# A change to a kernel

A Trainium2 kernel in raw Bass. Each change is traced through the code before it is run; then its result is given, and at the end why.

## The inputs

The reference program's inputs, by name, type and shape:

~~~text
x: float32 [64, 256, 256]
ctx_768: float32 [64, 120, 192]
L0_xattn_Wq: float32 [256, 256]
L0_xattn_Wk: float32 [192, 256]
L0_xattn_Wv: float32 [192, 256]
L0_xattn_Wo: float32 [256, 256]
L0_xattn_bo: float32 [256]
L0_ffn_ln1_g: float32 [256]
L0_ffn_ln1_b: float32 [256]
L0_ffn_w1: float32 [1024, 256]
L0_ffn_b1: float32 [1024]
L0_ffn_ln2_g: float32 [1024]
L0_ffn_ln2_b: float32 [1024]
L0_ffn_w2: float32 [256, 1024]
L0_ffn_b2: float32 [256]
~~~

## The kernel

This version passes the check below. Parts that the changes do not touch are left out, as marked.

~~~python
from contextlib import ExitStack
import numpy as np
import concourse.bass as bass
from concourse import mybir
P = 128
ALU = mybir.AluOpType
ACT = mybir.ActivationFunctionType
AX = mybir.AxisListType
F32 = mybir.dt.float32
F16 = mybir.dt.float16
BF16 = mybir.dt.bfloat16
HEADS = 8
LN_EPS = 1e-5
QMAX = 127.0
CLIP = 1e-5
MAGIC = 12582912.0
def live(b, n):
    return not isinstance(b, int) or 0 <= b < n
def after(eng, sem, count):
    if not (isinstance(count, int) and count <= 0):
        eng.wait_ge(sem, count)
def steps(eng, first, last, skew_first, skew_last, body):
    for i in range(first, skew_first):
        body(i, i % 2)
    with eng.Fori(skew_first, skew_last - 1, 2) as i:
        for p in range(2):
            body(i + p, p)
    for i in range(skew_last, last):
        body(i, i % 2)
def xattn_ffn(nc, x, ctx_kv, wq, wk, wv, wo, bo, ln1_g, ln1_b, w1, b1, ln2_g, ln2_b, w2, b2, out):
    NB, ROWS, D = x.shape
    _, KV, DC = ctx_kv.shape
    F = w1.shape[0]
    T = ROWS // P
    C = D // P
    CP = DC // 2
    FC = F // P
    HD = D // HEADS
    HC = HEADS // C
    SCALE = float(HD) ** -0.5
    TERMS = 3 * HD
    STACK = TERMS + 2
    NBIAS = 6
    with ExitStack() as ctx:
        def sb(name, shape, dt=F32, scope=ctx):
            return scope.enter_context(nc.sbuf_tensor(name, shape, dt))
        def sem(name):
            return ctx.enter_context(nc.semaphore(name))
        banks = ctx.enter_context(nc.psum_tensor("banks", [P, 8, 512], F32))
        bank = [banks[:, n, :] for n in range(4)]
        pair_a = banks[:, 4:6, :]
        pair_b = banks[:, 6:8, :]
        ident = sb("ident", [P, P])
        ident_h = sb("ident_h", [P, P], F16)
        ident_b = sb("ident_b", [P, P], BF16)
# ... lines 56 to 59 left out
        wo_sb = sb("wo_sb", [P, C, D])
        wk_sb = sb("wk_sb", [CP, 2, D])
        wv_sb = sb("wv_sb", [CP, 2, D])
        bo_bc = sb("bo_bc", [P, D])
        neg_half = sb("neg_half", [P, 2 * T])
# ... lines 65 to 105 left out
        x_loaded = [sem(f"x_loaded{p}") for p in range(2)]
        ctx_loaded = [sem(f"ctx_loaded{p}") for p in range(2)]
        stats_done = sem("stats_done")
        pool_chain = sem("pool_chain")
        xn_done = sem("xn_done")
        xt_ps = sem("xt_ps")
        xt_done = sem("xt_done")
        ctxt_ps = sem("ctxt_ps")
        ctxt_done = sem("ctxt_done")
        q_ps = sem("q_ps")
        qhi_done = sem("qhi_done")
        qlo_done = sem("qlo_done")
        k_ps = sem("k_ps")
        v_ps = sem("v_ps")
        khi_done = sem("khi_done")
        klo_done = sem("klo_done")
        v_done = sem("v_done")
        stacked = [sem(f"stacked{p}") for p in range(2)]
        max_ps = sem("max_ps")
# ... lines 125 to 139 left out
        y_ps = sem("y_ps")
        x1_done = sem("x1_done")
        x1_stats = sem("x1_stats")
        x1_chain = sem("x1_chain")
# ... lines 144 to 156 left out
        res_loaded = [sem(f"res_loaded{p}") for p in range(2)]
        xt_p = bank[0][:, :].rearrange("p (c n) -> p c n", c=C)
        y_p = bank[0][:, :].rearrange("p (t n) -> p t n", t=T)
        q_p = bank[1][:, :].rearrange("p (c n) -> p c n", c=C)
        spread_p = bank[1][:, :].rearrange("p (c n) -> p c n", c=C)
        ctxt_p = bank[2][0:CP, 0:2 * KV].rearrange("p (c n) -> p c n", c=2)
        nmt_p = bank[2][0:2 * HEADS, 0:ROWS // 2].bitcast(F16)
        v_p = bank[2][0:KV, 512 - D:512]
        k_p = bank[3][:, 0:C * KV].rearrange("p (c n) -> p c n", c=C)
        sum_p = bank[3][:, 512 - ROWS:512]
        s_p = pair_a
        sc_p = pair_b
        o_p = pair_b[:, 0, :].rearrange("p (c n) -> p c n", c=C)
        N_CONST = 5 + C
        with nc.Block() as block:
            @block.sync
            def _(sp):
                for dst, src in (
                    (wq_sb[:, :, :], wq.rearrange("(c p) n -> p c n", p=P)),
                    (wk_sb[:, :, :], wk.rearrange("(c p) n -> p c n", p=CP)),
                    (wv_sb[:, :, :], wv.rearrange("(c p) n -> p c n", p=CP)),
                    (wo_sb[:, :, :], wo.rearrange("(c p) n -> p c n", p=P)),
                    (bo_bc[:, :], bo.rearrange("(a n) -> a n", a=1).to_broadcast([P, D])),
                ):
                    sp.dma_start(dst, src).then_inc(s_load, 16)
                for dst, src in (
                    (w1_raw[:, :, :], w1.rearrange("(c p) n -> p c n", p=P)),
                    (w2_raw[:, :, :], w2.rearrange("(c p) n -> p c n", p=P)),
                    (b1_row[:, :], b1.rearrange("(a n) -> a n", a=1)),
                ):
                    sp.dma_start(dst, src).then_inc(w_load, 16)
                for dst, src in ((g1_bc, ln1_g), (b1n_bc, ln1_b), (g2_bc, ln2_g), (b2n_bc, ln2_b), (b2_bc, b2)):
                    n = src.shape[0]
                    sp.dma_start(dst[:, :], src.rearrange("(a n) -> a n", a=1).to_broadcast([P, n])).then_inc(rows_load, 16)
                sp.wait_ge(s_load, 16 * 5)
            @block.gpsimd
            def _(pool):
                n = 0
                for m in (ident, ident_h, ident_b):
                    pool.memset(m[:, :], 0.0).then_inc(s_id, 1)
                    n += 1
                    pool.wait_ge(s_id, n)
                    pool.affine_select(out=m[:, :], in_=m[:, :], compare_op=ALU.not_equal, fill=1.0,
                                       base=0, pattern=[[-1, P]], channel_multiplier=1).then_inc(s_id, 1)
                    n += 1
                pool.memset(eps_t[:, :], LN_EPS).then_inc(s_const, 1)
                pool.memset(q_max[:, :], QMAX).then_inc(s_const, 1)
                pool.memset(neg_half[:, :], -0.5).then_inc(s_const, 1)
                pool.memset(neg_one[:, :], -1.0).then_inc(s_const, 1)
                pool.memset(spread[:, :, :], 0.0).then_inc(s_id, 1)
                n += 1
                for c in range(C):
                    for j in range(HC):
                        pool.wait_ge(s_id, n)
                        v = spread[:, c, 32 * j:32 * j + 32]
                        pool.affine_select(out=v, in_=v, compare_op=ALU.not_equal, fill=1.0,
                                           base=-(32 * j + 16 * c), pattern=[[0, 32]],
                                           channel_multiplier=1).then_inc(s_id, 1)
                        n += 1
                pool.wait_ge(s_id, n)
            @block.vector
            def _(dve):
                dve.memset(ones[:, :], 1.0).then_inc(s_const, 1)
                dve.memset(sum_sel[:, :, :], 0.0).then_inc(s_sel, 1)
                dve.wait_ge(s_sel, 1)
                for c in range(C):
                    dve.memset(sum_sel[:, c, 16 * c:16 * c + 16], 1.0).then_inc(s_const, 1)
        with nc.Block() as block:
            @block.sync
            def _(sp):
                sp.wait_ge(s_b1, 4)
                for n, part in enumerate((0, 1, 2, 0, 1, 0)):
                    sp.dma_start(bias_mov[n:n + 1, :], b1_part[0:1, part, :]).then_inc(rows_load, 16)
                sp.wait_ge(rows_load, 16 * (5 + NBIAS))
            @block.vector
            def _(dve):
                dve.wait_ge(w_load, 16 * 3)
                dve.tensor_copy(b1_part[:, 0, :], b1_row[:, :]).then_inc(s_b1, 1)
                dve.wait_ge(s_b1, 1)
                dve.tensor_tensor(b1_res[:, :], b1_row[:, :], b1_part[:, 0, :], ALU.subtract).then_inc(s_b1, 1)
                dve.wait_ge(s_b1, 2)
                dve.tensor_copy(b1_part[:, 1, :], b1_res[:, :]).then_inc(s_b1, 1)
                dve.wait_ge(s_b1, 3)
                dve.tensor_tensor(b1_part[:, 2, :], b1_res[:, :], b1_part[:, 1, :], ALU.subtract).then_inc(s_b1, 1)
                for m, w in enumerate((w1_raw, w2_raw)):
                    dve.tensor_reduce(w_abs[:, m:m + 1], w[:, :, :], AX.XY, ALU.add,
                                      apply_absolute_value=True).then_inc(s_prep, 1)
                dve.wait_ge(s_wtr, 1)
                dve.tensor_scalar(w_mean[:, :], bank[0][:, 0:2], 1.0 / (F * D), CLIP, ALU.mult, ALU.max).then_inc(s_prep, 1)
                dve.wait_ge(s_prep, 3)
                dve.reciprocal(w_inv[:, :], w_mean[:, :]).then_inc(s_prep, 1)
                dve.tensor_scalar(dq_w[:, :], w_mean[:, :], 1.0 / QMAX, None, ALU.mult).then_inc(s_prep, 1)
                dve.wait_ge(s_prep, 5)
                dve.tensor_scalar(inv_dq1[:, :], w_inv[:, 0:1], QMAX, None, ALU.mult).then_inc(s_prep, 1)
                for m, (w, wt) in enumerate(((w1_raw, w1_q), (w2_raw, w2_q))):
                    dve.tensor_scalar(w[:, :, :], w[:, :, :], w_inv[:, m:m + 1], MAGIC, ALU.mult, ALU.add).then_inc(s_prep, 1)
                    dve.wait_ge(s_prep, 7 + 3 * m)
                    dve.tensor_scalar(w[:, :, :], w[:, :, :], MAGIC, 1.0, ALU.subtract, ALU.min).then_inc(s_prep, 1)
                    dve.wait_ge(s_prep, 8 + 3 * m)
                    dve.tensor_scalar(wt[:, :, :], w[:, :, :], -1.0, None, ALU.max).then_inc(s_prep, 1)
                n = 0
                for c in range(C):
                    n += 1
                    dve.wait_ge(s_wtr, n + 1)
                    dve.tensor_copy(w1_t[:, c, :], bank[n % 2][:, :].bitcast(BF16)).then_inc(s_wcp, 1)
                for g in range(2):
                    n += 1
                    dve.wait_ge(s_wtr, n + 1)
                    dve.tensor_copy(w2_t[:, 4 * g:4 * g + 4, :].rearrange("p f n -> p (f n)"),
                                    bank[n % 2][:, :].bitcast(BF16)).then_inc(s_wcp, 1)
            @block.tensor
            def _(pe):
                pe.wait_ge(s_prep, 2)
                pe.matmul(bank[0][:, 0:2], ones[:, :], w_abs[:, :], start=True, stop=True).then_inc(s_wtr, 1)
                pe.wait_ge(s_prep, 12)
                n = 0
                for c in range(C):
                    n += 1
                    if n > 2:
                        pe.wait_ge(s_wcp, n - 2)
                    for f in range(FC):
                        mm = pe.transpose(bank[n % 2][:, 64 * f:64 * f + 64].bitcast(BF16),
                                          w1_q[:, f, c * P:(c + 1) * P], ident_b[:, :])
                    mm.then_inc(s_wtr, 1)
                for g in range(2):
                    n += 1
                    pe.wait_ge(s_wcp, n - 2)
                    for f in range(4):
                        for c in range(C):
                            o = 64 * (2 * f + c)
                            mm = pe.transpose(bank[n % 2][:, o:o + 64].bitcast(BF16),
                                              w2_q[:, c, (4 * g + f) * P:(4 * g + f + 1) * P], ident_b[:, :])
                    mm.then_inc(s_wtr, 1)
        prep_mem.close()
        attn_mem = ctx.enter_context(ExitStack())
        x_in = sb("x_in", [P, 2, T, D], scope=attn_mem)
        ctx_in = sb("ctx_in", [KV, 2, DC], scope=attn_mem)
        x_st = sb("x_st", [P, 2, T, 6], scope=attn_mem)
        x_mv = sb("x_mv", [P, 2, T, 2], scope=attn_mem)
        x_ve = sb("x_ve", [P, 2, T], scope=attn_mem)
        x_r = sb("x_r", [P, 2, T], scope=attn_mem)
        x_nm = sb("x_nm", [P, 2, T], scope=attn_mem)
        xn = sb("xn", [P, 2, T, D], scope=attn_mem)
        xt = sb("xt", [P, 2, C, ROWS], scope=attn_mem)
        ctx_t = sb("ctx_t", [CP, 2, 2, KV], scope=attn_mem)
        parts = sb("parts", [P, 2, 4, C, ROWS], F16, scope=attn_mem)
        v_sb = sb("v_sb", [KV, 2, D], scope=attn_mem)
        stack = sb("stack", [STACK, 2, 2, HC, C, ROWS], F16, scope=attn_mem)
        neg_max = sb("neg_max", [P, 2, T, HEADS], scope=attn_mem)
        nm_part = sb("nm_part", [P, 2, T, 2 * HEADS], F16, scope=attn_mem)
        nm_t = sb("nm_t", [2 * HEADS, 2, ROWS], F16, scope=attn_mem)
        probs = sb("probs", [KV, 2, HEADS, ROWS], scope=attn_mem)
        inv_sum = sb("inv_sum", [P, 2, ROWS], scope=attn_mem)
        o_t = sb("o_t", [P, 2, C, ROWS], scope=attn_mem)
# ... lines 311 to 329 left out
        A0, A1, L0, L1 = -5, NB + 3, 4, NB - 6
        def left(b):
            return min(b, NB) if isinstance(b, int) else b
        with nc.Block() as block:
            @block.sync
            def _(sp):
                def restack(b, p):
                    if isinstance(b, int) and b == 0:
                        sp.wait_ge(qlo_done, 1)
                    else:
                        sp.wait_ge(max_done, (b - 1) * T + 1)
                    for n, (q, k) in enumerate(((0, 2), (1, 2), (0, 3))):
                        for j in range(HC):
                            sp.dma_start(stack[HD * n:HD * n + HD, p, :, j, :, :],
                                         parts[HD * j:HD * j + HD, p, q:k + 1:k - q, :, :]).then_inc(stacked[p], 16)
                def step(i, p):
                    q = 1 - p
                    if live(i + 2, NB):
                        restack(i + 2, p)
                    b = i - 1
                    if live(b, NB):
                        sp.wait_ge(x1_done, b + 1)
                        sp.dma_start(out[b].rearrange("(t p) n -> p t n", p=P), xr[:, q, :, :]).then_inc(x1_stored[q], 16)
                    if live(i, NB):
                        if not live(i + 2, NB):
                            after(sp, h_centred, i - 1)
                        after(sp, x1_stored[p], (i - p) * 8)
                        sp.dma_start(xr[:, p, :, :], x[i].rearrange("(t p) n -> p t n", p=P)).then_inc(xr_loaded[p], 16)
                    b = i + 4
                    if live(b, NB):
                        after(sp, ctxt_ps, b - 1)
                        sp.dma_start(ctx_in[:, p, :], ctx_kv[b]).then_inc(ctx_loaded[p], 16)
                sp.wait_ge(stack_ready, 4)
                steps(sp, A0, A1, L0, L1, step)
                for p in range(2):
                    sp.wait_ge(x1_stored[p], NB * 8)
            @block.gpsimd
            def _(pool):
                def load(b, p):
                    after(pool, xn_done, b - 1)
                    pool.dma_start(x_in[:, p, :, :], x[b].rearrange("(t p) n -> p t n", p=P)).then_inc(x_loaded[p], 16)
                def step(i, p):
# ... lines 372 to 381 left out
                    if live(b, NB):
                        pool.wait_ge(stats_done, b + 1)
                        pool.tensor_tensor(x_r[:, p, :], x_ve[:, p, :], neg_half[:, 0:T], ALU.pow).then_inc(pool_chain, 1)
                        after(pool, xt_ps, b - 1)
                        pool.wait_ge(pool_chain, b + 1)
                    c = i - 3
# ... lines 388 to 392 left out
                    if live(b, NB):
                        for t in range(T):
                            last = pool.tensor_scalar(xn[:, p, t, :], x_in[:, p, t, :], x_nm[:, p, t:t + 1],
                                                      x_r[:, p, t:t + 1], ALU.add, ALU.mult)
                        last.then_inc(xn_done, 1)
                    b = i - 3
                    if live(b, NB):
# ... lines 400 to 405 left out
                        last.then_inc(hq_done, 1)
                        pool.wait_ge(split_chain, b * 5 + 2)
                        pool.tensor_tensor(h_res[:, q, :], h_a[:, q, :], bias_p[:, q, :, 0], ALU.subtract).then_inc(split_chain, 1)
                        pool.wait_ge(split_chain, b * 5 + 3)
                        pool.tensor_tensor(bias_p[:, q, :, 3:5], h_res[:, q, :].unsqueeze(2).to_broadcast([P, T, 2]),
                                           ones[:, 0:2 * T].rearrange("p (t n) -> p t n", t=T), ALU.mult).then_inc(split_chain, 1)
                        pool.wait_ge(split_chain, b * 5 + 4)
                        pool.tensor_tensor(h_res2[:, q, :], h_res[:, q, :], bias_p[:, q, :, 3], ALU.subtract).then_inc(split_chain, 1)
                        pool.wait_ge(split_chain, b * 5 + 5)
                        pool.tensor_tensor(bias_p[:, q, :, 5], h_res2[:, q, :], ones[:, 0:T], ALU.mult).then_inc(bias_done, 1)
                    b = i - 1
                    if live(b, NB):
                        pool.wait_ge(x1_norm, b + 1)
                        pool.tensor_tensor(f_r1[:, q, :], f_ve[:, q, :], neg_half[:, 0:T], ALU.pow).then_inc(f_chain, 1)
                        pool.wait_ge(f_chain, b * 6 + 1)
                        pool.tensor_tensor(f_sq[:, q, :], f_r1[:, q, :], f_r1[:, q, :], ALU.mult).then_inc(f_chain, 1)
                        pool.wait_ge(f_chain, b * 6 + 2)
                        pool.tensor_tensor(f_v2[:, q, :], f_sq[:, q, :], f_mv[:, q, :, 1], ALU.mult).then_inc(f_chain, 1)
                        pool.wait_ge(f_chain, b * 6 + 3)
                        pool.tensor_tensor(f_e2[:, q, :], f_v2[:, q, :], eps_t[:, :], ALU.add).then_inc(f_chain, 1)
                        pool.wait_ge(f_chain, b * 6 + 4)
                        pool.tensor_tensor(f_r2[:, q, :], f_e2[:, q, :], neg_half[:, 0:T], ALU.pow).then_inc(f_chain, 1)
                        pool.wait_ge(f_chain, b * 6 + 5)
                        pool.tensor_tensor(f_r[:, q, :], f_r1[:, q, :], f_r2[:, q, :], ALU.mult).then_inc(f_chain, 1)
                steps(pool, A0, A1, L0, L1, step)
            @block.vector
            def _(dve):
                for p in range(2):
                    dve.memset(stack[:, p, 1, :, :, :], 1.0).then_inc(stack_ready, 1)
                    dve.memset(parts[:, p, 2:4, :, KV:ROWS], 0.0).then_inc(stack_ready, 1)
                dve.wait_ge(s_const, N_CONST)
                def step(i, p):
                    q = 1 - p
                    def negated_max(b, q, t):
                        dve.wait_ge(max_ps, b * T + t + 1)
                        dve.tensor_reduce(neg_max[:, q, t, :].rearrange("p (h g) -> p g h", g=C),
                                          s_p[:, :, 0:HC * KV].rearrange("p g (h k) -> p g h k", h=HC),
                                          AX.X, ALU.max, negate=True).then_inc(max_done, 1)
                    b = i + 2
                    if live(b, NB):
                        dve.wait_ge(khi_done, b + 1)
                        dve.tensor_tensor(parts[:, p, 3, :, 0:KV], k_p, parts[:, p, 2, :, 0:KV], ALU.subtract).then_inc(klo_done, 1)
                    b = i + 4
                    if live(b, NB):
                        dve.wait_ge(x_loaded[p], (b - p) * 8 + 16)
                        after(dve, xn_done, b - 1)
                        for t in range(T):
                            last = dve.bn_stats(x_st[:, p, t, :], x_in[:, p, t, :])
                        last.then_inc(dve_chain, 1)
                    b = i + 2
                    if live(b, NB):
                        if live(i + 4, NB):
                            dve.wait_ge(dve_chain, i + 5)
                        dve.wait_ge(qhi_done, b + 1)
                        dve.tensor_tensor(parts[:, p, 1, :, :], q_p, parts[:, p, 0, :, :], ALU.subtract).then_inc(qlo_done, 1)
                    b = i + 4
                    if live(b, NB):
                        if not live(i + 2, NB):
                            dve.wait_ge(dve_chain, b + 1)
                        for t in range(T):
                            last = dve.bn_aggr(x_mv[:, p, t, :], x_st[:, p, t, :])
                        last.then_inc(aggr_done, 1)
                    if live(b, NB):
                        dve.wait_ge(aggr_done, b + 1)
                        dve.tensor_scalar(x_nm[:, p, :], x_mv[:, p, :, 0], -1.0, None, ALU.mult)
                        dve.tensor_scalar(x_ve[:, p, :], x_mv[:, p, :, 1], LN_EPS, None, ALU.add).then_inc(stats_done, 1)
                    if live(i + 1, NB):
                        negated_max(i + 1, q, 0)
                    c = i - 2
                    if live(c, NB):
                        dve.wait_ge(h_centred, c + 1)
                        dve.wait_ge(f_chain, c * 6 + 6)
                        for t in range(T):
                            last = dve.scalar_tensor_tensor(out=h[:, p, t, :], in0=h[:, p, t, :],
                                                            scalar=f_r[:, p, t:t + 1], in1=b1n_bc[:, :],
                                                            op0=ALU.mult, op1=ALU.add)
                        last.then_inc(h_chain, 1)
                    b = i - 1
                    if live(b, NB):
                        dve.wait_ge(xr_done, b + 1)
                        dve.wait_ge(y_ps, b + 1)
                        for t in range(T):
                            last = dve.tensor_tensor(xr[:, q, t, :], y_p[:, t, :], xr[:, q, t, :], ALU.add)
                        last.then_inc(x1_done, 1)
                    b = i + 1
                    if live(b, NB):
                        negated_max(b, q, 1)
                        after(dve, nmt_ps, b - 1)
                        dve.wait_ge(max_done, b * T + T)
                        dve.tensor_copy(nm_part[:, q, :, 0:HEADS], neg_max[:, q, :, :]).then_inc(nm_done, 1)
                        dve.wait_ge(nm_done, b * 2 + 1)
                        dve.tensor_tensor(nm_part[:, q, :, HEADS:2 * HEADS], neg_max[:, q, :, :],
                                          nm_part[:, q, :, 0:HEADS], ALU.subtract).then_inc(nm_done, 1)
                    if live(c, NB):
                        dve.wait_ge(h_chain, c * 3 + 1)
                        dve.tensor_reduce(h_max[:, p, :], h[:, p, :, :], AX.X, ALU.max,
                                          apply_absolute_value=True).then_inc(h_chain, 1)
                    if live(i, NB):
                        dve.wait_ge(o_ps, i + 1)
                        dve.reciprocal(inv_sum[:, p, :], sum_p).then_inc(inv_done, 1)
                    if live(c, NB):
                        dve.wait_ge(h_chain, c * 3 + 2)
                        dve.tensor_scalar(h_clip[:, p, :], h_max[:, p, :], CLIP, None, ALU.max).then_inc(h_chain, 1)
                    b = i - 3
                    if live(b, NB):
                        dve.wait_ge(bias_done, b + 1)
                        dve.tensor_tensor(bias_row[:, b, :, :], bias_p[:, q, :, :],
                                          ones[:, 0:T * NBIAS].rearrange("p (t n) -> p t n", t=T), ALU.mult).then_inc(bias_kept, 1)
                    if live(c, NB):
                        dve.wait_ge(h_chain, c * 3 + 3)
                        dve.reciprocal(h_inv[:, p, :], h_clip[:, p, :]).then_inc(h_scales, 1)
                        dve.tensor_tensor(h_dq[:, c, :], h_clip[:, p, :], dq_w[:, 0:1].to_broadcast([P, T]), ALU.mult)
                    b = i - 1
                    if live(b, NB):
                        dve.wait_ge(x1_done, b + 1)
                        after(dve, f_chain, (b - 1) * 6)
                        for t in range(T):
                            last = dve.bn_stats(f_st[:, q, t, :], xr[:, q, t, :])
                        last.then_inc(x1_stats, 1)
                    if live(i, NB):
                        if live(b, NB):
                            dve.wait_ge(x1_stats, b + 1)
                        dve.wait_ge(ot_done, i + 1)
                        dve.wait_ge(spread_ps, i + 1)
                        dve.tensor_tensor(o_t[:, p, :, :], spread_p, o_t[:, p, :, :], ALU.mult).then_inc(on_done, 1)
                    if live(b, NB):
                        if not live(i, NB):
                            dve.wait_ge(x1_stats, b + 1)
                        for t in range(T):
                            last = dve.bn_aggr(f_mv[:, q, t, :], f_st[:, q, t, :])
                        last.then_inc(x1_chain, 1)
                        dve.wait_ge(x1_chain, b + 1)
                        dve.tensor_scalar(f_ve[:, q, :], f_mv[:, q, :, 1], LN_EPS, None, ALU.add).then_inc(x1_norm, 1)
                        after(dve, hq_cast, b - 1)
                        for t in range(T):
                            last = dve.scalar_tensor_tensor(out=h[:, q, t, :], in0=xr[:, q, t, :],
                                                            scalar=f_mv[:, q, t, 0:1], in1=g1_bc[:, :],
                                                            op0=ALU.subtract, op1=ALU.mult)
                        last.then_inc(h_centred, 1)
                steps(dve, A0, A1, L0, L1, step)
            @block.scalar
            def _(act):
                def exps(b, p, units):
                    for u in units:
                        if u == 0:
                            after(act, o_ps, b - 1)
                        act.wait_ge(sc_ps, b * 4 + u + 1)
                        act.activation(probs[:, p, 2 * u:2 * u + 2, :],
                                       sc_p[0:KV, u % 2, :].rearrange("p (h n) -> p h n", h=2),
                                       ACT.Exp, scale=SCALE).then_inc(probs_done, 1)
                def step(i, p):
                    q = 1 - p
                    b = i + 2
                    if live(b, NB):
                        after(act, stacked[p], (b - p) * 96)
                        act.wait_ge(k_ps, b + 1)
                        act.activation(parts[:, p, 2, :, 0:KV], k_p, ACT.Copy).then_inc(khi_done, 1)
                        act.wait_ge(q_ps, b + 1)
                        act.activation(parts[:, p, 0, :, :], q_p, ACT.Copy).then_inc(qhi_done, 1)
                    if live(i, NB):
                        exps(i, p, (0, 1, 2, 3))
                    if live(i, NB):
                        after(act, y_ps, i - 1)
                        act.wait_ge(ov_ps, i + 1)
                        act.activation(o_t[:, p, :, :], o_p, ACT.Copy).then_inc(ot_done, 1)
                    b = i + 1
                    if live(b, NB):
                        after(act, sc_ps, 4 * (b - 1))
                        after(act, nm_stacked[q], (b - q) * 16)
                        act.wait_ge(nmt_ps, b + 1)
                        act.activation(nm_t[:, q, :], nmt_p, ACT.Copy).then_inc(nmt_done, 1)
                        act.wait_ge(nmt_done, b + 1)
                        for n in range(2):
                            r = TERMS + n
                            act.dma_start(stack[r:r + 1, q, 0, :, :, :],
                                          nm_t[n * HEADS:(n + 1) * HEADS, q, :]).then_inc(nm_stacked[q], 16)
                    b = i - 3
                    if live(b, NB):
                        act.wait_ge(hq_done, b + 1)
                        act.activation(hq[:, b, :, :], h[:, q, :, :], ACT.Copy, bias=-MAGIC).then_inc(hq_cast, 1)
                    b = i + 2
                    if live(b, NB):
                        act.wait_ge(v_ps, b + 1)
                        act.activation(v_sb[:, p, :], v_p, ACT.Copy).then_inc(v_done, 1)
                    b = i + 3
                    if live(b, NB):
                        act.wait_ge(xt_ps, b + 1)
                        act.activation(xt[:, q, :, :], xt_p, ACT.Copy).then_inc(xt_done, 1)
                        act.wait_ge(ctxt_ps, b + 1)
                        act.activation(ctx_t[:, q, :, :], ctxt_p, ACT.Copy).then_inc(ctxt_done, 1)
                steps(act, A0, A1, L0, L1, step)
            @block.tensor
            def _(pe):
                def scores(b, p, units):
                    for u in units:
                        if u == 0:
                            pe.wait_ge(nm_stacked[p], (b - p) * 16 + 32)
                            after(pe, ot_done, b)
                        after(pe, probs_done, b * 4 + u - 1)
                        for n in range(2):
                            h = 2 * u + n
                            last = pe.matmul(sc_p[0:KV, u % 2, n * ROWS:(n + 1) * ROWS],
                                             stack[:, p, 1, h % HC, h // HC, 0:KV], stack[:, p, 0, h % HC, h // HC, :],
                                             start=True, stop=True)
                        last.then_inc(sc_ps, 1)
                def maxima(b, p, t):
                    if t == 0:
                        pe.wait_ge(stacked[p], (b - p) * 96 + 192)
                    after(pe, max_done, b * T + t)
                    for h in range(HEADS):
                        last = pe.matmul(s_p[:, h // HC, (h % HC) * KV:(h % HC + 1) * KV],
                                         stack[0:TERMS, p, 0, h % HC, h // HC, t * P:(t + 1) * P],
                                         stack[0:TERMS, p, 1, h % HC, h // HC, 0:KV], start=True, stop=True)
                    last.then_inc(max_ps, 1)
                pe.wait_ge(stack_ready, 4)
                def step(i, p):
                    q = 1 - p
                    b = i + 2
                    if live(b, NB):
                        after(pe, inv_done, left(b - 2))
                        after(pe, klo_done, b)
                        pe.wait_ge(ctxt_done, b + 1)
                        for m in range(C):
                            for c in range(2):
                                last = pe.matmul(k_p[:, m, :], wk_sb[:, c, m * P:(m + 1) * P], ctx_t[:, p, c, :],
                                                 start=(c == 0), stop=(c == 1))
                        last.then_inc(k_ps, 1)
                        after(pe, on_done, left(b - 2))
                        after(pe, qlo_done, b)
                        pe.wait_ge(xt_done, b + 1)
                        for m in range(C):
                            for c in range(C):
                                last = pe.matmul(q_p[:, m, :], wq_sb[:, c, m * P:(m + 1) * P],
                                                 xt[:, p, c, :], start=(c == 0), stop=(c == C - 1))
                        last.then_inc(q_ps, 1)
                    if live(i, NB):
                        scores(i, p, (0, 1))
                    b = i - 1
                    if live(b, NB):
                        after(pe, xt_done, left(b + 4))
                        pe.wait_ge(on_done, b + 1)
                        for t in range(T):
                            for c in range(C):
                                last = pe.matmul(y_p[:, t, :], o_t[:, q, c, t * P:(t + 1) * P],
                                                 wo_sb[:, c, :], start=(c == 0), stop=(c == C - 1))
                        last.then_inc(y_ps, 1)
                    if live(i, NB):
                        scores(i, p, (2, 3))
                    if live(i + 1, NB):
                        maxima(i + 1, q, 0)
                    if live(i, NB):
                        pe.wait_ge(v_done, i + 1)
                        pe.wait_ge(probs_done, i * 4 + 4)
                        for c in range(C):
                            for j in range(HC):
                                h = HC * c + j
                                last = pe.matmul(o_p[32 * j:32 * j + 32, c, :], v_sb[:, p, h * HD:(h + 1) * HD],
                                                 probs[:, p, h, :], start=True, stop=True, skip_group_check=True)
                        last.then_inc(ov_ps, 1)
                    if live(i + 1, NB):
                        maxima(i + 1, q, 1)
                    if live(i, NB):
                        after(pe, klo_done, left(i + 3))
                        for c in range(C):
                            for j in range(HC):
                                last = pe.matmul(sum_p[32 * j:32 * j + 32, :], sum_sel[0:KV, c, :],
                                                 probs[:, p, HC * c + j, :], start=(c == 0),
                                                 stop=(c == C - 1), skip_group_check=True)
                        last.then_inc(o_ps, 1)
                    b = i + 1
                    if live(b, NB):
                        after(pe, ctxt_done, left(b + 2))
                        pe.wait_ge(nm_done, b * 2 + 2)
                        for t in range(T):
                            last = pe.transpose(nmt_p[:, t * P:(t + 1) * P], nm_part[:, q, t, :], ident_h[:, :])
                        last.then_inc(nmt_ps, 1)
                    b = i + 2
                    if live(b, NB):
                        after(pe, nmt_done, b)
                        pe.wait_ge(ctxt_done, b + 1)
                        for c in range(2):
                            last = pe.matmul(v_p, ctx_t[:, p, c, :], wv_sb[:, c, :],
                                             start=(c == 0), stop=(c == 1))
                        last.then_inc(v_ps, 1)
                    if live(i, NB):
                        after(pe, qlo_done, left(i + 3))
                        pe.wait_ge(inv_done, i + 1)
                        for c in range(C):
                            last = pe.matmul(spread_p[:, c, :], spread[:, c, :], inv_sum[:, p, :],
                                             start=True, stop=True)
                        last.then_inc(spread_ps, 1)
                    b = i + 3
                    if live(b, NB):
                        pe.wait_ge(xn_done, b + 1)
                        after(pe, xt_done, b)
                        after(pe, x1_done, b - 3)
                        for c in range(C):
                            for t in range(T):
                                last = pe.transpose(xt_p[:, c, t * P:(t + 1) * P],
                                                    xn[:, q, t, c * P:(c + 1) * P], ident[:, :])
                        last.then_inc(xt_ps, 1)
                        after(pe, v_done, b)
                        pe.wait_ge(ctx_loaded[q], (b - q) * 8 + 16)
                        for c in range(2):
                            last = pe.transpose(ctxt_p[:, c, :], ctx_in[:, q, c * CP:(c + 1) * CP],
                                                ident[0:KV, 0:KV])
                        last.then_inc(ctxt_ps, 1)
                steps(pe, A0, A1, L0, L1, step)
        attn_mem.close()
        NT = NB * T
        bias_st = sb("bias_st", [NBIAS, 2, P], BF16)
        h_t = sb("h_t", [P, 2, C, P], BF16)
        g = sb("g", [P, 2, F])
        g_sum = sb("g_sum", [P, 2])
        g_nm = sb("g_nm", [P, 2])
        g_dev = sb("g_dev", [P, 2, F], BF16)
        g_ssq = sb("g_ssq", [P, 2])
        g_ve = sb("g_ve", [P, 2])
        g_r = sb("g_r", [P, 2])
        gn = sb("gn", [P, 2, F])
        g_max = sb("g_max", [P, 2])
        g_clip = sb("g_clip", [P, 2])
        g_inv = sb("g_inv", [P, 2])
        g_qs = sb("g_qs", [P, 2])
        g_dq = sb("g_dq", [P, 2])
        g_t = sb("g_t", [P, 2, FC, P], BF16)
        res = sb("res", [P, 2, D])
        ht_ps = sem("ht_ps")
        ht_done = sem("ht_done")
        u_ps = sem("u_ps")
        gelu_done = sem("gelu_done")
        gnm_done = sem("gnm_done")
        ssq_done = sem("ssq_done")
        gve_done = sem("gve_done")
        gr_done = sem("gr_done")
        g_centred = sem("g_centred")
        g_chain = sem("g_chain")
        g_scales = sem("g_scales")
        gdq_done = sem("gdq_done")
        gqs_done = sem("gqs_done")
        gq_done = sem("gq_done")
        res_done = sem("res_done")
        gt_ps = sem("gt_ps")
        gt_done = sem("gt_done")
        y2_ps = sem("y2_ps")
        out_done = sem("out_done")
        stored = [sem(f"stored{p}") for p in range(2)]
        gt_p = banks[:, 0:2, :].rearrange("p g (f n) -> p (g f) n", n=P)
        y2_p = bank[2][:, 0:D]
        ht_p = bank[3][:, 0:C * P // 2].bitcast(BF16).rearrange("p (c n) -> p c n", c=C)
        biast_p = bank[3][0:NBIAS, 512 - P:512]
        u_p = [pair_a.rearrange("p a n -> p (a n)"), pair_b.rearrange("p a n -> p (a n)")]
        out_rows = out.rearrange("b (t p) n -> (b t) p n", p=P)
        A0, A1, L0, L1 = -4, NT + 2, 4, NT - 4
        with nc.Block() as block:
            @block.sync
            def _(sp):
                def step(j, p):
                    if live(j - 2, NT):
                        sp.wait_ge(out_done, j - 1)
                        sp.dma_start(out_rows[j - 2], res[:, p, :]).then_inc(stored[p], 16)
                    if live(j, NT):
                        after(sp, stored[p], (j - p) * 8)
                        sp.dma_start(res[:, p, :], out_rows[j]).then_inc(res_loaded[p], 16)
                steps(sp, A0, A1, L0, L1, step)
                for p in range(2):
                    sp.wait_ge(stored[p], NT * 8)
            @block.gpsimd
            def _(pool):
                def step(j, p):
                    q = 1 - p
                    if live(j + 2, NT):
                        after(pool, g_chain, j * 3 + 1)
                        pool.wait_ge(gve_done, j + 3)
                        pool.tensor_tensor(g_r[:, p:p + 1], g_ve[:, p:p + 1], neg_half[:, 0:1], ALU.pow).then_inc(gr_done, 1)
                    if live(j - 1, NT):
                        pool.wait_ge(res_loaded[q], (j - 1 - q) * 8 + 16)
                        pool.tensor_tensor(res[:, q, :], res[:, q, :], b2_bc[:, :], ALU.add).then_inc(res_done, 1)
                    if live(j, NT):
                        pool.wait_ge(g_scales, j + 1)
                        pool.tensor_tensor(g_qs[:, p:p + 1], g_inv[:, p:p + 1], q_max[:, 0:1], ALU.mult).then_inc(gqs_done, 1)
                        pool.wait_ge(gqs_done, j + 1)
                        pool.tensor_tensor(g_dq[:, p:p + 1], g_clip[:, p:p + 1], dq_w[:, 1:2], ALU.mult).then_inc(gdq_done, 1)
                        pool.tensor_scalar(gn[:, p, :], gn[:, p, :], g_qs[:, p:p + 1], MAGIC,
                                           ALU.mult, ALU.add).then_inc(gq_done, 1)
                steps(pool, A0, A1, L0, L1, step)
            @block.vector
            def _(dve):
                def step(j, p):
                    q = 1 - p
                    if live(j, NT):
                        dve.wait_ge(g_centred, j + 1)
                        dve.wait_ge(gr_done, j + 1)
                        dve.scalar_tensor_tensor(out=gn[:, p, :], in0=gn[:, p, :], scalar=g_r[:, p:p + 1],
                                                 in1=b2n_bc[:, :], op0=ALU.mult, op1=ALU.add).then_inc(g_chain, 1)
                    if live(j - 2, NT):
                        dve.wait_ge(res_done, j - 1)
                        dve.wait_ge(gdq_done, j - 1)
                        dve.wait_ge(y2_ps, j - 1)
                        dve.scalar_tensor_tensor(out=res[:, p, :], in0=y2_p, scalar=g_dq[:, p:p + 1],
                                                 in1=res[:, p, :], op0=ALU.mult, op1=ALU.add).then_inc(out_done, 1)
                    if live(j, NT):
                        dve.wait_ge(g_chain, j * 3 + 1)
                        dve.tensor_reduce(g_max[:, p:p + 1], gn[:, p, :], AX.X, ALU.max,
                                          apply_absolute_value=True).then_inc(g_chain, 1)
                    if live(j + 1, NT):
                        after(dve, gt_ps, j)
                        dve.wait_ge(gnm_done, j + 2)
                        dve.scalar_tensor_tensor(out=gn[:, q, :], in0=g[:, q, :], scalar=g_nm[:, q:q + 1],
                                                 in1=g2_bc[:, :], op0=ALU.add, op1=ALU.mult).then_inc(g_centred, 1)
                    if live(j, NT):
                        dve.wait_ge(g_chain, j * 3 + 2)
                        dve.tensor_scalar(g_clip[:, p:p + 1], g_max[:, p:p + 1], CLIP, None, ALU.max).then_inc(g_chain, 1)
                        dve.wait_ge(g_chain, j * 3 + 3)
                        dve.reciprocal(g_inv[:, p:p + 1], g_clip[:, p:p + 1]).then_inc(g_scales, 1)
                steps(dve, A0, A1, L0, L1, step)
            @block.scalar
            def _(act):
                def step(j, p):
                    q = 1 - p
                    b = j + 2
                    if live(b, NT):
                        after(act, g_centred, b - 1)
                        act.wait_ge(u_ps, b + 1)
                        act.activation(g[:, p, :], u_p[p], ACT.Gelu, scale=h_dq_rows[:, b, :],
                                       accum_out=g_sum[:, p:p + 1]).then_inc(gelu_done, 1)
                        act.wait_ge(gelu_done, b + 1)
                        act.activation(g_nm[:, p:p + 1], g_sum[:, p:p + 1], ACT.Copy, scale=-1.0 / F).then_inc(gnm_done, 1)
                        act.wait_ge(gnm_done, b + 1)
                        act.activation(g_dev[:, p, :], g[:, p, :], ACT.Square, bias=g_nm[:, p:p + 1],
                                       accum_out=g_ssq[:, p:p + 1]).then_inc(ssq_done, 1)
                        after(act, gr_done, b - 1)
                        act.wait_ge(ssq_done, b + 1)
                        act.activation(g_ve[:, p:p + 1], g_ssq[:, p:p + 1], ACT.Identity, bias=eps_t[:, 0:1],
                                       scale=1.0 / F).then_inc(gve_done, 1)
                    b = j - 1
                    if live(b, NT):
                        act.wait_ge(gt_ps, b + 1)
                        after(act, y2_ps, b - 1)
                        act.activation(g_t[:, q, :, :], gt_p, ACT.Copy, bias=-MAGIC).then_inc(gt_done, 1)
                    b = j + 4
                    if live(b, NT):
                        act.wait_ge(ht_ps, b + 1)
                        after(act, u_ps, b - 1)
                        act.activation(h_t[:, p, :, :], ht_p, ACT.Copy)
                        act.activation(bias_st[:, p, :], biast_p, ACT.Copy).then_inc(ht_done, 1)
                steps(act, A0, A1, L0, L1, step)
            @block.tensor
            def _(pe):
                def step(j, p):
                    q = 1 - p
                    b = j + 3
                    if live(b, NT):
                        pe.wait_ge(ht_done, b + 1)
                        after(pe, gelu_done, b - 1)
                        for n in range(F // 512):
                            cols = slice(n * 512, (n + 1) * 512)
                            for c in range(C):
                                pe.matmul(u_p[q][:, cols], h_t[:, q, c, :], w1_t[:, c, cols],
                                          start=(c == 0), stop=False)
                            last = pe.matmul(u_p[q][:, cols], bias_st[:, q, :], bias_mov[:, cols],
                                             start=False, stop=True)
                        last.then_inc(u_ps, 1)
                    b = j + 4
                    if live(b, NT):
                        after(pe, ht_done, b)
                        for c in range(C):
                            pe.transpose(ht_p[:, c, :], hq_rows[:, b, c * P:(c + 1) * P], ident_b[:, :])
                        pe.matmul(biast_p, bias_rows[:, b, :], ident_b[:, :], start=True, stop=True).then_inc(ht_ps, 1)
                    b = j - 1
                    if live(b, NT):
                        pe.wait_ge(gq_done, b + 1)
                        after(pe, gt_done, b)
                        for f in range(FC):
                            last = pe.transpose(gt_p[:, f, :], gn[:, q, f * P:(f + 1) * P], ident[:, :])
                        last.then_inc(gt_ps, 1)
                        pe.wait_ge(gt_done, b + 1)
                        after(pe, out_done, b)
                        for f in range(FC):
                            last = pe.matmul(y2_p, g_t[:, q, f, :], w2_t[:, f, :],
                                             start=(f == 0), stop=(f == FC - 1))
                        last.then_inc(y2_ps, 1)
                steps(pe, A0, A1, L0, L1, step)
INS = ["x", "ctx_768", "L0_xattn_Wq", "L0_xattn_Wk", "L0_xattn_Wv", "L0_xattn_Wo", "L0_xattn_bo",
       "L0_ffn_ln1_g", "L0_ffn_ln1_b", "L0_ffn_w1", "L0_ffn_b1", "L0_ffn_ln2_g", "L0_ffn_ln2_b",
       "L0_ffn_w2", "L0_ffn_b2"]
def kernel(**inputs):
# ... lines 893 to 896 left out
    for name in INS:
        a = np.ascontiguousarray(inputs[name])
        arrays[f"in_{name}"] = a
        args.append(nc.dram_tensor(f"in_{name}", a.shape, mybir.dt.from_np(a.dtype), kind="ExternalInput").ap())
    out = nc.dram_tensor("out", inputs["x"].shape, F32, kind="ExternalOutput").ap()
# ... lines 902 to 905 left out
~~~

## The check

Each version is built for the chip and then run in the instruction-level simulator with its race detector on. The run must end, and the outputs must be finite and agree with the reference within bounds. A version can fail by a data race, a semaphore race, a deadlock, NaN or inf, wrong values, a read of memory that it has not written, or a refusal by the build. The simulator fills memory that was never written with NaN and refuses most reads of bytes that still belong to an earlier tile.

## Change 1, to the kernel above

~~~diff
--- before.py
+++ after.py
@@ -568,6 +568,12 @@
                         after(act, y_ps, i - 1)
                         act.wait_ge(ov_ps, i + 1)
                         act.activation(o_t[:, p, :, :], o_p, ACT.Copy).then_inc(ot_done, 1)
+                    b = i + 3
+                    if live(b, NB):
+                        act.wait_ge(ctxt_ps, b + 1)
+                        act.activation(ctx_t[:, q, :, :], ctxt_p, ACT.Copy).then_inc(ctxt_done, 1)
+                        act.wait_ge(xt_ps, b + 1)
+                        act.activation(xt[:, q, :, :], xt_p, ACT.Copy).then_inc(xt_done, 1)
                     b = i + 1
                     if live(b, NB):
                         after(act, sc_ps, 4 * (b - 1))
@@ -587,12 +593,6 @@
                     if live(b, NB):
                         act.wait_ge(v_ps, b + 1)
                         act.activation(v_sb[:, p, :], v_p, ACT.Copy).then_inc(v_done, 1)
-                    b = i + 3
-                    if live(b, NB):
-                        act.wait_ge(xt_ps, b + 1)
-                        act.activation(xt[:, q, :, :], xt_p, ACT.Copy).then_inc(xt_done, 1)
-                        act.wait_ge(ctxt_ps, b + 1)
-                        act.activation(ctx_t[:, q, :, :], ctxt_p, ACT.Copy).then_inc(ctxt_done, 1)
                 steps(act, A0, A1, L0, L1, step)
             @block.tensor
             def _(pe):
@@ -672,9 +672,25 @@
                                                  probs[:, p, HC * c + j, :], start=(c == 0),
                                                  stop=(c == C - 1), skip_group_check=True)
                         last.then_inc(o_ps, 1)
+                    b = i + 3
+                    if live(b, NB):
+                        after(pe, v_done, b - 1)
+                        pe.wait_ge(ctx_loaded[q], (b - q) * 8 + 16)
+                        for c in range(2):
+                            last = pe.transpose(ctxt_p[:, c, :], ctx_in[:, q, c * CP:(c + 1) * CP],
+                                                ident[0:KV, 0:KV])
+                        last.then_inc(ctxt_ps, 1)
+                        pe.wait_ge(xn_done, b + 1)
+                        after(pe, xt_done, b)
+                        after(pe, x1_done, b - 3)
+                        for c in range(C):
+                            for t in range(T):
+                                last = pe.transpose(xt_p[:, c, t * P:(t + 1) * P],
+                                                    xn[:, q, t, c * P:(c + 1) * P], ident[:, :])
+                        last.then_inc(xt_ps, 1)
                     b = i + 1
                     if live(b, NB):
-                        after(pe, ctxt_done, left(b + 2))
+                        after(pe, ctxt_done, left(b + 3))
                         pe.wait_ge(nm_done, b * 2 + 2)
                         for t in range(T):
                             last = pe.transpose(nmt_p[:, t * P:(t + 1) * P], nm_part[:, q, t, :], ident_h[:, :])
@@ -694,22 +710,6 @@
                             last = pe.matmul(spread_p[:, c, :], spread[:, c, :], inv_sum[:, p, :],
                                              start=True, stop=True)
                         last.then_inc(spread_ps, 1)
-                    b = i + 3
-                    if live(b, NB):
-                        pe.wait_ge(xn_done, b + 1)
-                        after(pe, xt_done, b)
-                        after(pe, x1_done, b - 3)
-                        for c in range(C):
-                            for t in range(T):
-                                last = pe.transpose(xt_p[:, c, t * P:(t + 1) * P],
-                                                    xn[:, q, t, c * P:(c + 1) * P], ident[:, :])
-                        last.then_inc(xt_ps, 1)
-                        after(pe, v_done, b)
-                        pe.wait_ge(ctx_loaded[q], (b - q) * 8 + 16)
-                        for c in range(2):
-                            last = pe.transpose(ctxt_p[:, c, :], ctx_in[:, q, c * CP:(c + 1) * CP],
-                                                ident[0:KV, 0:KV])
-                        last.then_inc(ctxt_ps, 1)
                 steps(pe, A0, A1, L0, L1, step)
         attn_mem.close()
         NT = NB * T
~~~

### Trace

1. The diff, hunk by hunk.
- Hunk 1: ScalarE's b = i+3 block (reads `ctxt_p` in bank 2 and `xt_p` in bank 0, writes `ctx_t`, `xt`) now follows the `o_t` copy, with ctxt first.
- Hunk 2: the block leaves the end of ScalarE's step, with its waits on `xt_ps` and `ctxt_ps`.
- Hunk 3: PE's b = i+3 transposes now follow the `sum_p` matmuls, with ctxt first. The wait becomes `v_done` b-1, and the `nmt_p` wait becomes `ctxt_done` left(b+3).
- Hunk 4: the old PE block goes, with `after(pe, v_done, b)`.

2. Bank 2 holds `ctxt_p` (words 0:2·KV), `nmt_p` (words 0:ROWS//2) and `v_p` (words 512-D:512). `ctxt_p` and `nmt_p` both start at partition 0, word 0, so they share bytes. New PE order in step i: ctxt(i+3), xt(i+3), nmt(i+1), v(i+2). New ScalarE order: `o_t`(i), `ctx_t`(i+3), `xt`(i+3), `nm_t`(i+1), `v_sb`(i+2).

3. Can the ctxt(i+3) write meet an older reader? `after(pe, v_done, b - 1)` is `v_done` ≥ i+2, the copy of v(i+1) in ScalarE step i-1, the last bank 2 read of that step. In the same PE step i-1, `after(pe, nmt_done, b)` with b = i+1 already waited for the copy of nm(i). Step -3: wait -1, skipped, no earlier user. Step -1: `v_done` ≥ 1, v(0) copied in step -2. Step 4: `v_done` ≥ 6, v(5) from step 3. Both readers have completed.

4. nmt(i+1) overwrites `ctxt_p`. left(b+3) = i+4 is the copy of ctx(i+3), same step. Step -1: `ctxt_done` ≥ 3, batches 0..2, given in steps -3..-1. Tail: batch NB-1 is copied in step NB-4, count NB; steps NB-3 and NB-2 are clamped to NB. The `Fori` ends at i = NB-7, where the unclamped i+4 = NB-3 is reachable.

5. v(i+2) write: `after(pe, nmt_done, b)` ≥ i+2 is the copy of nm(i+1) in this step, for i ≥ -1. Step -2 is different: nm(-1) is not live, so the `ctxt_done` left(b+3) wait is skipped, and `after(pe, nmt_done, 0)` is skipped too.

6. What then separates v(0) from the read of ctx(1) in step -2? PE writes ctx(1), increments `ctxt_ps` to 2, runs xt(1), then waits only `pe.wait_ge(ctxt_done, b + 1)` with b = 0, that is ≥ 1: the copy of ctx(0). ScalarE reads `ctxt_p` for batch 1 after `ctxt_ps` ≥ 2, giving `ctxt_done` = 2. Between the two PE points stand `xn_done` ≥ 2 (GpSimd), `xt_done` ≥ 1 (ScalarE step -3) and `x1_done` -2 (skipped). The printed GpSimd waits before xn(1) are `xn_done` b-1 in `load`, `stats_done`, `xt_ps` b-1 = 0 and `pool_chain`; none follows ScalarE step -2. Lines 372 to 381 and 388 to 392 are left out. So the v(0) matmul into bank 2 is unordered against ScalarE's read of bank 2, both from partition 0. The Trainium skill, "PSUM — Partial Sum Buffer", states that two engines on one bank and quadrant collide even at disjoint columns. In the old order ctx(1) was written after `v_done` ≥ 1; that wait went with hunk 4.

7. Bank 0 holds `xt_p` and `y_p`. xt(i+3) waits `xt_done` ≥ i+3 (copy of xt(i+2)) and `x1_done` ≥ i (VectorE's read of y(i-1)). y(i-1) waits `xt_done` ≥ left(i+3). These counts still name the right batches.

8. Is `x1_done` ≥ i reachable this early? VectorE step i needs `y_ps` ≥ i and `max_ps` of maxima(i+1, 0), both earlier in PE step i. Its `o_ps` and `spread_ps` waits come after the `x1_done` increment. `xr_done` is incremented in left-out lines.

9. Cycles with ScalarE? `ctxt_ps` ≥ i+4 and `xt_ps` ≥ i+4 precede nmt in PE order, and ScalarE's preceding wait `ov_ps` ≥ i+1 comes earlier still. `xn_done` ≥ i+4 is xn(i+3); its index line is left out, but VectorE forms its statistics in step i-1 (b = i+4). `ctx_loaded` for i+3 is issued in SP step i-1, behind `x1_done` ≥ i-1. The printed lines show no cycle.

10. SBUF slots. `ctx_t[q]`(i+3) overwrites batch i+1, read by k and v in PE step i-1; `ctxt_ps` ≥ i+4 comes from a later PE instruction, and the Trainium skill, "TensorE: Matmul & The Clock Gate", states that matmuls end in program order. `xt[q]` is covered likewise by `xt_ps`. `ctx_in` reload waits `ctxt_ps` b-1, GpSimd's `xn` write waits `xt_ps` b-1; batch counts are unchanged.

11. Weighing. Steady state and tail hold; no deadlock shows. The one open pair is in prologue step -2: the v(0) matmul against ScalarE's copy of ctx(1), in bank 2, with no semaphore chain between them in the printed code on any schedule. The columns may be disjoint, so the finding rests on the bank conflict. The forecast is a data race in PSUM bank 2.

Verdict before the run: it fails with a data race (chance of passing: 22 in 100).

### Result

The version failed with a data race.

~~~text
PsumBankConflict: PSUM bank conflict (core 0): Activation READ(banks) and the earlier PE WRITE(banks) both use PSUM bank 2, partitions 0-31, and nothing orders them: the earlier instruction is PE instruction #55 and engine Activation is only synchronized with PE instructions through #49.
Prior Instruction I-2319 :  PE Matmult out=[dt.float32@banks_set+1280:[[4096, 120], [1, 256]]] in=[dt.float32@wv_sb_set+256:[[512, 96], [1, 256]], dt.float32@ctx_t_set+120:[[480, 96], [1, 120]]] start_tensor_calc=False stop_tensor_calc=True tile_size=(128, 128) tile_position=(0, 0)  update:S[v_ps]++1
Current Instruction I-1861 : ACT Activation wait:S[ctxt_ps]>=2 out=[dt.float32@ctx_t_set+240:[[480, 96], [1, 240]]] in=[dt.float32@banks_set+1024:[[4096, 96], [1, 240]], 0, 1, 0] func=ActivationFunctionType.Copy  update:S[ctxt_done]++1
~~~

## Trying a fix

Step 6 found this. I-2319, updating `v_ps`, is the v(0) matmul; I-1861, waiting `ctxt_ps` >= 2, is the ctx(1) copy. Both use bank 2, partitions 0-31. The v wait must count the newest copy: `ctxt_done` at left(b+2), which is 2 for b = 0.

~~~diff
--- before.py
+++ after.py
@@ -699,5 +699,5 @@
                     if live(b, NB):
                         after(pe, nmt_done, b)
-                        pe.wait_ge(ctxt_done, b + 1)
+                        pe.wait_ge(ctxt_done, left(b + 2))
                         for c in range(2):
                             last = pe.matmul(v_p, ctx_t[:, p, c, :], wv_sb[:, c, :],
~~~

In step -2 the v(0) matmul now waits for `ctxt_done` >= 2, the copy of ctx(1). That copy needs only earlier PE work, so no cycle appears. From step -1 on, the `nmt_p` wait already asks for the same count, i+4; in the tail `left` stops at NB, which the last copy reaches. Steps -3 to 0 recounted show no other open bank 2 pair. The remaining risk is a fault resting on left-out GpSimd lines. Chance of passing: 90 in 100.

The patched version passed the check.

The pass confirms that counting the ctx(1) copy orders the reported pair and that the earlier transposes otherwise hold, in the simulator only; the patched version was not run on a chip. The patch cures the fault. Only step -2 gains order, because later steps already make the `nmt_p` block wait for that count. It gives up the overlap of the v(0) matmul with that copy, which was the fault, and keeps the whole move.

## Why change 1 failed

The rule is in the message and in the Trainium skill, "PSUM — Partial Sum Buffer": two engines on one bank and quadrant collide even at disjoint columns.

In the passing kernel the `v_p` matmul came before the ctx transposes, which waited on `after(pe, v_done, b)`, so the copy followed v(0) and its evacuation. On a chip an overlap would raise the collision error and can corrupt the read, by that page (not run); it depends on timing.

The trace in hindsight. Step 6 decided it, after step 5 singled out step -2. The message settles step 11's doubt: the copy reads words 0:240 of the bank and the matmul writes words 256:512, which are disjoint, so the bank conflict alone fails the run. Step 6 leaned on left-out GpSimd lines; the message shows that they order nothing for this pair. Steps 8 and 9 rested on left-out lines for `xr_done` and the batch index of `xn_done`; the patched version, which differs in one wait, passes the simulator, so the move brings no deadlock there.

To carry over. When a PSUM write and its copy move earlier in a software-pipelined step, list every other user of that bank and recount the waits in the prologue and tail trips, where a `live` guard or a count of zero can drop the wait that orders them in steady state. Accesses by two engines to disjoint columns of one bank and quadrant still need that order.
